# A change to a kernel

A Trainium2 kernel in raw Bass. Each change is traced through the code before it is run; then its result is given, and at the end why.

## The inputs

From the reference program:

~~~python
kernel_name = 'mk_gnn_resnorm_d2_gnn_r8_989f23'
~~~

The reference program's inputs, by name, type and shape:

~~~text
x: float32 [12500, 64]
src: int32 [400000]
dst: int32 [400000]
edge_attr_64: float32 [400000, 64]
L0_gnn_W1_l: float32 [64, 64]
L0_gnn_b1_l: float32 [64]
L0_gnn_W1_r: float32 [64, 64]
L0_gnn_W2_l: float32 [64, 64]
L0_gnn_b2_l: float32 [64]
L0_gnn_W2_r: float32 [64, 64]
L1_gnn_Wq: float32 [64, 64]
L1_gnn_bq: float32 [64]
L1_gnn_Wk: float32 [64, 64]
L1_gnn_bk: float32 [64]
L1_gnn_We: float32 [64, 64]
L1_gnn_be: float32 [64]
L1_gnn_Wv: float32 [64, 64]
L1_gnn_bv: float32 [64]
~~~

## The kernel

This version passes the check below. Parts that the changes do not touch are left out, as marked.

~~~python
from contextlib import ExitStack
import numpy as np
import concourse.bass as bass
from concourse import mybir
F32 = mybir.dt.float32
BF16 = mybir.dt.bfloat16
F16 = mybir.dt.float16
I32 = mybir.dt.int32
ALU = mybir.AluOpType
ACT = mybir.ActivationFunctionType
AX = mybir.AxisListType.X
ENG = mybir.EngineType
P = 128
D = 64
HEADS = 4
HD = D // HEADS
K = 5
# ... lines 18 to 23 stand in the diff
EE_A, EE_B = 3, 2
AHEAD = 2
SUM_SLOTS = SLOTS - 1
BEHIND = 2
FREE = SLOTS - 1
QUERIES = 3
W = 10
# ... lines 31 to 33 left out
def program(nc, x, edges, dst, W1l, b1, W1r, W2l, b2, W2r, Wq, bq, Wk, bk, We, be, Wv, bv, edge_attr, out):
    N = x.shape[0]
    E = dst.shape[0]
    NB = -(-N // P)
# ... lines 38 to 40 left out
    G = E // GE
    TURNS = G // SLOTS
# ... lines 43 to 47 left out
    GC = TURNS
    GS = G - GC
    SUM_RING = SUBS * SUM_SLOTS
    ROWS = SUBS * W
    HALF = NB // 2
# ... lines 53 to 56 left out
    h_rows = nc.dram_tensor("h_rows", (NB * P, D), F32, kind="Internal").ap()
    kv_rows = nc.dram_tensor("kv_rows", (NB * P, 2 * D), F32, kind="Internal").ap()
    ee_rows = nc.dram_tensor("ee_rows", (G, P, K * D), F32, kind="Internal").ap()
    be_dram = nc.dram_tensor("be_dram", (SPLIT, D), BF16, kind="Internal").ap()
    span_dram = nc.dram_tensor("span_dram", (4, TURNS, SLOTS), I32, kind="Internal").ap()
    with ExitStack() as ctx:
        def sb(name, shape, dt):
            return ctx.enter_context(nc.sbuf_tensor(name, shape, dt))
        def psum(name, shape, dt=F32):
            return ctx.enter_context(nc.psum_tensor(name, shape, dt))
        def sem(name):
            return ctx.enter_context(nc.semaphore(name))
# ... lines 69 to 72 left out
        degree = sb("degree", [P, NB], F32)
        src_ids = sb("src_ids", [P, RING, K], I32)
        dst_ids = sb("dst_ids", [P, (G + AHEAD) * K], I32)
# ... lines 76 to 82 stand in the diff
        attr = sums_space[:, 0:at].rearrange("p (i f) -> p i f", i=EE_A)
        edge_space = sb("edge_space", [P, max(tiles_b, SLOTS) * K * D], F32)
        ee_out = (sums_space[:, at:at + tiles_a * K * D].rearrange("p (i f) -> p i f", i=tiles_a),
# ... lines 86 to 92 left out
        hot = sb("hot", [P, SLOTS, K, P], BF16)
        attention_space = sb("attention_space", [P, K * P // 2 + K * D], F32)
        kqe = attention_space[:, K * P // 2:].rearrange("p (k f) -> p k f", k=K)
        attrT = sb("attrT", [P, PAIRS, P], F32)
        score = sb("score", [P, K * HEADS], F32)
        clipped = sb("clipped", [P, K * HEADS], F32)
# ... lines 99 to 113 stand in the diff
            part = late[:, spare_at[0] - count:spare_at[0]]
            return part if dt == F32 else part.bitcast(dt)
        place, pair, offset, beyond = (spare(SUBS * K) for _ in range(4))
        place_i, block_i, ring_src = (spare(SUBS * K, I32) for _ in range(3))
        outside = spare(2 * K).rearrange("p (m k) -> p m k", m=2)
# ... lines 119 to 124 stand in the diff
        after_h = node_h[:].rearrange("p b f -> p (b f)")
        hot32 = after_h[:, 0:SLOTS * K * P].rearrange("p (u k n) -> p u k n", u=SLOTS, k=K)
        at = SLOTS * K * P
# ... lines 128 to 135 left out
        hotT = after_h[:, at:at + SLOTS * K * P // 2].bitcast(BF16).rearrange("p (u k e) -> p u k e", u=SLOTS, k=K)
        at += SLOTS * K * P // 2
# ... lines 138 to 144 stand in the diff
        mid = between[:, CH * 4 * D:CH * 5 * D].rearrange("p (i f) -> p i f", i=CH)
        assert 2 * D == P and CH * 5 * D <= K * NB * W // 2
        total = sb("total", [P, 2, CH], F32)
        raw_queries = message[:].rearrange("p u k d -> p (u k d)")[:, 0:3 * CH * D].rearrange("p (a i f) -> p a i f", a=3, i=CH)
        assert 3 * CH <= SLOTS * K
# ... lines 150 to 156 stand in the diff
        unit = sb("unit", [P, 1], F32)
        assert 10 * D <= CH * 2 * D
        w_in = stage[0:D].rearrange("p i f -> p (i f)")[:, 0:10 * D].rearrange("p (w f) -> p w f", w=10)
        w1 = sb("w1", [P, D], F32)
        w2 = sb("w2", [P, D], F32)
# ... lines 162 to 173 stand in the diff
            "p (r e) -> p r e", r=SLOTS)
        later = node_h[0:1].rearrange("p b f -> p (b f)")
        srow = later[:, 0:3 * (G + 1)].rearrange("p (m g) -> p m g", m=3)
        at = 3 * (G + 1)
        irow = later[:, at:at + 4 * G].bitcast(I32).rearrange("p (m g) -> p m g", m=4)
        at += 4 * G
        before = later[:, at:at + G + 1].bitcast(I32)
# ... lines 181 to 185 left out
        crow = later[:, at:at + 8 * (GC + 1)].rearrange("p (m g) -> p m g", m=8)
        at += 8 * (GC + 1)
# ... lines 188 to 194 stand in the diff
        assert GS + 8 + GC <= K * P // 2 + K * D
        ps_sum = psum("ps_sum", [P, 512])
        ps_t = psum("ps_t", [P, 1024])
        ps_e = psum("ps_e", [P, 512])
        ps_hot32 = psum("ps_hot32", [P, 512])
        ps_q = psum("ps_q", [P, 512])
        ps_kv = psum("ps_kv", [P, 1024])
# ... lines 202 to 210 stand in the diff
                      ps_kv[:, 512:512 + SUBS * (D + 1)].rearrange("p (s f) -> p s f", s=SUBS))
        numbers = ps_t[:, 512:1024].bitcast(F16)[:, 0:NB * W]
# ... lines 213 to 220 left out
        assert sum(count for _, count, _ in kvq_parts) == CH
# ... lines 222 to 248 left out
        be_ready, be_stored, be_landed = sem("be_ready"), sem("be_stored"), sem("be_landed")
# ... lines 250 to 254 left out
        def hold(engine):
            engine.nop(nofuse=True)
        class Pass:
            def __init__(self, name):
                self.got = [sem(f"{name}_got{u}") for u in range(SLOTS)]
                self.hot = sem(f"{name}_hot")
                self.summed = sem(f"{name}_summed")
# ... lines 262 to 268 stand in the diff
                        sem(f"{name}_o_{n}") for n in ("got", "hot", "summed", "added", "step"))
                    self.number = sem(f"{name}_number")
                else:
# ... lines 272 to 279 left out
                    self.message = sem("att_message")
# ... lines 281 to 298 left out
        sum_x, sum_h, att, extra = Pass("sx"), Pass("sh"), Pass("att"), Extra()
# ... lines 300 to 316 left out
        def sum_words(engine, turn, ahead, n):
            _, words = nc.values_load_multi_w_load_instructions(
                sum_table[0:1, bass.ds(turn * SUM_SLOTS + (BEHIND + 1 - ahead), n)],
                engines=[engine], min_val=0, max_val=2**31 - 1,
                skip_runtime_bounds_check_because="any word is one of the table's, which are not negative")
            return [(w & 65535, (w >> 16) & 127, w >> 23) for w in words]
# ... lines 323 to 335 left out
        beyond_at = {3 * s + SLOTS: s for s in range(SUBS)}
# ... lines 337 to 339 left out
        def block_at(b):
            return nc.s_assert_within(
                b, 0, NB - 1, skip_runtime_bounds_check_because="blocks come from destinations below N, by the table")
# ... lines 343 to 345 left out
        def _(sp):
# ... lines 347 to 406 left out
            def feed_attention(p):
# ... lines 408 to 413 left out
                def products(t, part):
                    first, end = PARTS[part]
                    sp.wait_ge(p.message, t * SLOTS + end)
                    sp.dma_start(ee_in[:, first:end].rearrange("p u k f -> p u (k f)"),
                                 ee_v[:, bass.ds(t * SLOTS + first, end - first), :]).then_inc(p.ee[part], 16)
# ... lines 419 to 432 left out
                with sp.Fori(0, BIG - 1) as T:
                    for j in range(SUBS):
                        turn(T * SUBS + j, SLOTS)
                        for part, (_, end) in enumerate(PARTS):
                            if j + 1 == end:
                                load_sources(part, T + 1, 2 * (2 * BIG + T + 1) + part, SLOTS, 0)
                with sp.Fori(TURNS - SUBS, TURNS - 2) as t:
                    turn(t, SLOTS)
# ... lines 441 to 447 stand in the diff
            load_sources(1, 0, 1, SUM_SLOTS, GC)
            sp.wait_ge(dst_in, 16 * 3)
# ... lines 450 to 455 left out
            with sp.Fori(0, CHUNKS - 1) as c:
                sp.wait_ge(d_end.normed, c + 1)
                sp.dma_start(out_full[:, bass.ds(c * CH, CH), :], node_x[:, bass.ds(c * CH, CH), D:2 * D]).then_inc(d_end.stored, 16)
# ... lines 459 to 463 left out
        def _(pool):
            nc.gpsimd.memset(ident[:], 0.0).then_inc(idents, 1)
# ... lines 466 to 478 left out
            def gather(p, through, phase, table_rows, into, width):
                def row_gather(into_slot, ids, got):
                    nc.gpsimd.indirect_dma_start(
                        out=into_slot, out_offset=None, in_=table_rows, in_offset=bass.IndirectOffsetOnAxis(ap=ids, axis=0),
                    ).then_inc(got, 16)
                def beyond_windows(T, j):
                    skipped, _, _, some = counted_words(ENG.Pool, T * SUBS + j, 1)[0]
                    with pool.If(some):
                        pool.wait_ge(p.number, T * NUMBERS + NUMBERS)
# ... lines 488 to 494 stand in the diff
                            if j == first:
                                pool.wait_ge(ids_in, T * (16 * len(PARTS)) + 16 * (phase * BIG * len(PARTS) + part + 1))
                        for u in range(slots):
                            at = j * slots + u
                            if not (first_slots_free and at < SLOTS):
                                pool.wait_ge(through, T * (SUBS * slots) + at + 1)
                                hold(pool)
                            if phase < 2 and at in beyond_at:
                                if first_slots_free and at == min(beyond_at):
                                    pool.wait_ge(table_ready, 1)
                                beyond_windows(T, beyond_at[at])
                            for k in range(K):
                                row_gather(into[:, at % SLOTS, k, 0:width], src_ids[:, at, k:k + 1], p.got[at % SLOTS])
                if phase == 2:
                    with pool.Fori(0, BIG) as T:
                        ring(T, False, SLOTS)
                elif phase:
                    with pool.Fori(0, BIG) as T:
                        ring(T, False, SUM_SLOTS)
                else:
                    ring(0, True, SUM_SLOTS)
                    with pool.Fori(1, BIG) as T:
                        ring(T, False, SUM_SLOTS)
# ... lines 518 to 521 left out
            def split_queries(c):
                raw, rest = raw_queries[:, c % 2], raw_queries[:, 2]
                into = node_q[:, c * CH:(c + 1) * CH, :]
                pool.wait_ge(d_kvq.read, c + 1)
                nc.gpsimd.tensor_copy(into[:, :, 0:D], raw).then_inc(split_step, 1)
                pool.wait_ge(split_step, 3 * c + 1)
                nc.gpsimd.tensor_tensor(rest, raw, into[:, :, 0:D], ALU.subtract).then_inc(split_step, 1)
                pool.wait_ge(split_step, 3 * c + 2)
                nc.gpsimd.tensor_copy(into[:, :, D:2 * D], rest).then_inc(split_step, 1)
# ... lines 531 to 539 stand in the diff
                    split_queries(c - 1)
            split_queries(CHUNKS - 1)
            pool.wait_ge(d_kvq.stored, 16 * CHUNKS)
# ... lines 543 to 546 left out
        def _(pe):
# ... lines 548 to 552 left out
            for i in range(3):
                last = nc.tensor.transpose(ps_t[0:D, 512 + i * D:512 + (i + 1) * D], w_in[:, 4 + i, :], ident[0:D, 0:D])
            last.then_inc(wT, 1)
# ... lines 556 to 564 stand in the diff
                pe.wait_ge(attr_in, landed)
                pe.wait_ge(ee_copied, e + 1)
                for pair in range(PAIRS):
                    tp = nc.tensor.transpose(ps_t[:, pair * P:(pair + 1) * P], attr[:, i, pair * P:(pair + 1) * P], ident[:])
                tp.then_inc(ee_turned, 1)
            def edge_products(e):
                pe.wait_ge(ee_copied, e + 2)
                nc.tensor.matmul(ps_e[:, 0:PAIRS * P], ones16[:], be_parts[:].rearrange("p i d -> p (i d)"), start=True, stop=False)
                for pair in range(PAIRS):
                    mm = nc.tensor.matmul(ps_e[:, pair * P:(pair + 1) * P], attrT[:, pair, :], we2[:],
                                          start=False, stop=(pair == PAIRS - 1))
                mm.then_inc(ee_made, 1)
            def sum_pairs(p, phase, first_e, per, nodes, width, rows_there, there):
                assert per < SUM_SLOTS
                def count_tile(T, s, k):
# ... lines 580 to 583 left out
                    for half, bank in enumerate(ps_counts):
                        mm = nc.tensor.matmul(bank, place_hot[:, k, :], pair_hot[:, k, half * HALF * W:(half + 1) * HALF * W],
                                              start=(k == 0), stop=(k == K - 1))
                    mm.then_inc(p.counted, 1)
                def count_rows(T, first, end):
# ... lines 589 to 591 left out
                    for b in range(first, end):
                        mm = nc.tensor.matmul(ps_rows[:, 0:width], counts[:, b, :], nodes[:, b, D:D + width],
                                              start=(b == 0), stop=(b == NB - 1))
                    if end == NB:
                        mm.then_inc(p.rows, 1)
                def sum_windows(T):
                    pe.wait_ge(p.row_hot, T + 1)
                    for to, one_hots in zip(ps_windows, row_hots):
                        for s in range(SUBS):
                            mm = nc.tensor.matmul(to[:, s, 0:width], one_hots[0:ROWS, s, :], rows[0:ROWS, 0:width], start=True, stop=True)
                    mm.then_inc(p.row_summed, 1)
                def sum_beyond(T, s):
                    skipped, _, _, some = counted_words(ENG.PE, T * SUBS + s, 1)[0]
                    with pe.If(some):
                        pe.wait_ge(p.o_got, skipped * (16 * K) + 16 * K)
                        hold(pe)
                        with pe.Fori(0, NB) as b:
                            n = skipped * NB + b
# ... lines 610 to 616 stand in the diff
                        words = sum_words(ENG.PE, t, 0, SUM_SLOTS)
                        for u in range(SUM_SLOTS):
# ... lines 619 to 628 stand in the diff
                                count_rows(T, *blocks_at[at])
                            with pe.If(more):
                                with pe.Fori(0, more) as i:
                                    n = before + i
# ... lines 633 to 639 stand in the diff
                                edge_products(t * per + (first_e + made_at[per].index(u)))
                            if u in turned_at[per]:
                                i = turned_at[per].index(u)
                                turn_attr(i, t * per + (first_e + i), t * 16 + 16 * (phase * TURNS + 1))
                    sum_windows(T)
            def turn_blocks(nodes, c, first, end, bank, done, columns_of=slice(None)):
                for i in range(first, end):
                    tp = nc.tensor.transpose(bank[:, (i - first) * P:(i - first + 1) * P], nodes[:, c * CH + i, columns_of], ident[:])
                tp.then_inc(done, 1)
            def layer_one(d):
                def turn(c):
                    pe.wait_ge(d.meant, c + 1)
                    for half, (first, end, bank) in enumerate(one_banks[c % 2]):
                        if c >= 2:
                            pe.wait_ge(d.copied, 2 * (c - 2) + half + 1)
                        turn_blocks(node_x, c, first, end, bank, d.turned)
                def multiply(c):
                    to = one_products[c % 2]
# ... lines 658 to 660 left out
                    for i in range(CH):
                        mm = nc.tensor.matmul(to[:, i * D:(i + 1) * D], turned_rows[c % 2][:, i, :], w1[:], start=True, stop=True)
                    mm.then_inc(d.product, 1)
# ... lines 664 to 668 left out
            def layer_two(d, kvq):
                def turn(kind, c):
# ... lines 671 to 674 left out
                    for half, (first, end) in enumerate(HALVES):
                        at, bank = two_use(kind, c, half)
# ... lines 677 to 682 left out
                def multiply(c):
# ... lines 684 to 686 left out
                    for i in range(CH):
                        mm = nc.tensor.matmul(ps_q[:, i * D:(i + 1) * D], stageT[:, i, :], w2[:], start=True, stop=True)
                    mm.then_inc(d.product, 1)
                def keys_values_queries(c):
# ... lines 691 to 695 left out
                    for first, count, to in kvq_parts:
                        for i in range(count):
                            mm = nc.tensor.matmul(to[:, i * 3 * D:(i + 1) * 3 * D], stage[0:D + 1, first + i, :], wkvq[:],
                                                  start=True, stop=True)
                    mm.then_inc(kvq.product, 1)
# ... lines 701 to 711 left out
            def query_rows(to, turned, block_rows):
                for k in range(K):
                    for s in range(SPLIT):
                        mm = nc.tensor.matmul(to[:, k * D:(k + 1) * D], turned[:, k, :], block_rows[:, s * D:(s + 1) * D],
                                              start=False, stop=False)
# ... lines 717 to 723 stand in the diff
                    with pe.Fori(0, more) as j:
                        pe.wait_ge(x.hot_c, before + j + 1)
                        query_rows(ps_query[u], hotT_x, q_block_x).then_inc(x.query, 1)
                nc.tensor.matmul(ps_query[u][:, 0:1], ones16[:], zeros16[:, 0:1], start=False, stop=True).then_inc(p.query, 1)
            def sum_messages(to, one_hots, messages):
                for k in range(K):
                    mm = nc.tensor.matmul(to, one_hots[:, k, :], messages[:, k, :], start=(k == 0), stop=(k == K - 1))
                return mm
            def extra_sums(x, word, u):
                before, first, more = word
                with pe.If(more):
                    with pe.Fori(0, more) as j:
                        pe.wait_ge(x.hot32, before + j + 1)
                        sum_messages(ps_extra, hot32_x, message[:, u]).then_inc(x.summed, 1)
            def attend(p, x):
                def turn(t, last):
                    words = group_words(ENG.PE, t, 1, SLOTS + QUERIES + 1)
                    for u in range(SLOTS):
                        g = t * SLOTS + u
                        of = (u - 1) % SLOTS
                        pe.wait_ge(p.message, g + SLOTS)
                        sum_messages(ps_node[(u + QUERIES) % SLOTS], hot32[:, of], message[:, of])
                        extra_sums(x, words[u], of)
                        if not (last and u + QUERIES >= SLOTS):
# ... lines 748 to 753 stand in the diff
                with pe.Fori(0, TURNS - 1) as t:
                    turn(t, False)
                turn(TURNS - 1, True)
                pe.wait_ge(p.message, G + SLOTS)
                sum_messages(ps_node[QUERIES], hot32[:, SLOTS - 1], message[:, SLOTS - 1]).then_inc(p.summed, 1)
# ... lines 759 to 767 left out
        def _(act):
# ... lines 769 to 816 left out
            def edge_tiles(p, first_e, per, parts_before):
# ... lines 818 to 824 left out
                def copy_tile(e):
                    act.wait_ge(ee_turned, e + 1)
                    act.wait_ge(ee_made, e + 1)
                    nc.scalar.copy(attrT[:], ps_t[:, 0:PAIRS * P].rearrange("p (i j) -> p i j", i=PAIRS)).then_inc(ee_copied, 1)
                def copy_products(e, into):
# ... lines 830 to 840 stand in the diff
                                if u in made_at[per]:
                                    made = made_at[per].index(u)
# ... lines 843 to 850 left out
                        nc.scalar.dma_start(ee_v[:, bass.ds(T * (SUBS * per) + (first_e + first * per), (end - first) * per), :],
                                            ee_out[part][:, 0:(end - first) * per, :]).then_inc(ee_stored, 16)
# ... lines 853 to 859 left out
            def block_edges(apart, into, ids, b, done, count, ready):
                nc.scalar.activation(apart, ids, ACT.Square, bias=opposite[:, bass.ds(b, 1)]).then_inc(done, 1)
                act.wait_ge(done, count)
                nc.scalar.activation(into, apart.rearrange("n (e k) -> n k e", k=K), ACT.Relu, bias=unit[:], scale=-1.0).then_inc(ready, 1)
            def block_queries(into, b):
                nc.scalar.copy(into.rearrange("p (a f) -> p a f", a=1), node_q[:, bass.ds(b, 1), :])
            def prepare(g, turn, u, word):
                before, first, more = word
# ... lines 868 to 892 left out
            words = group_words(ENG.Activation, 0, 0, QUERIES + 1)
# ... lines 894 to 905 left out
        def _(dve):
# ... lines 907 to 915 left out
            v.engine_nop().then_inc(att.scored, 1)
            v.engine_nop().then_inc(ee_stored, 16)
            for s in (ee_copied, ee_made, sum_x.x_added, sum_h.x_added):
                v.engine_nop().then_inc(s, 1)
# ... lines 920 to 925 stand in the diff
                    v.engine_nop().then_inc(p.counted, 1)
                for one in (p.copied, p.rows, p.o_added):
                    v.engine_nop().then_inc(one, 1)
            for _ in range(SLOTS - 1):
                v.engine_nop().then_inc(att.message, 1)
            v.memset(node_x[:, FULL, :], 0.0).then_inc(consts, 1)
# ... lines 932 to 944 stand in the diff
            v.tensor_reduce(span[:, 2, :], dst_all, AX, ALU.min)
            st.link(v.tensor_reduce(span[:, 4, :], dst_all, AX, ALU.max))
            st.link(v.tensor_tensor(span[:, 3, :], span[:, 4, :], span[:, 2, :], ALU.subtract))
# ... lines 948 to 950 left out
            v.tensor_tensor(span[:, 0, :], span[:, 4, :], span[:, 1, :], ALU.subtract)
            st.link(v.tensor_single_scalar(span[:, 1, :], span[:, 1, :], 16, ALU.logical_shift_left))
# ... lines 953 to 959 stand in the diff
            st.link(v.tensor_copy(be_split[:, 1, :], be_row[:, 1, :]))
            v.tensor_tensor(be_split[:, 2, :], be_row[:, 1, :], be_split[:, 1, :], ALU.subtract).then_inc(be_ready, 1)
# ... lines 962 to 969 left out
            v.engine_nop().then_inc(w_ready, 1)
# ... lines 971 to 999 left out
            v.tensor_copy(window, ps_e[:, 0:2 * GC].rearrange("p (m g) -> p m g", m=2)).then_inc(table_ready, 1)
# ... lines 1001 to 1008 left out
            def one_hot(g, b, into):
                return v.scalar_tensor_tensor(into, dst_ids[:, bass.ds(g * K, K)].rearrange("p (k o) -> p k o", o=1).to_broadcast([P, K, P]),
                                              base[:, bass.ds(b, 1)], columns.rearrange("p (o n) -> p o n", o=1).to_broadcast([P, K, P]),
                                              ALU.subtract, ALU.is_equal)
            def add_rows(b, sums, nodes, count_edges):
                if count_edges:
# ... lines 1015 to 1020 stand in the diff
                                       ALU.subtract, ALU.is_equal).then_inc(ready, 1)
            def ring_numbers(p, T):
# ... lines 1023 to 1037 left out
            def pair_hots(p, T, s, k):
# ... lines 1039 to 1041 left out
                v.tensor_scalar(pair_hot[:, k, :], numbers, pair[:, at:at + 1], None, ALU.is_equal).then_inc(p.pair_hot, 1)
            def beyond_window(p, T, s, nodes, count_edges):
                skipped, _, _, some = counted_words(ENG.DVE, T * SUBS + s, 1)[0]
                with dve.If(some):
                    v.tensor_scalar(outside[:, 0, :], pair[:, s * K:(s + 1) * K], 4096.0, -1e6, ALU.is_lt, ALU.mult).then_inc(p.o_step, 1)
                    dve.wait_ge(p.o_step, skipped * 2 + 1)
                    v.tensor_tensor(outside[:, 1, :], outside[:, 0, :], dst_ids[:, bass.ds(T * (SUBS * K) + s * K, K)], ALU.add).then_inc(p.o_step, 1)
                    dve.wait_ge(p.o_step, skipped * 2 + 2)
# ... lines 1050 to 1060 stand in the diff
                width = D + 1 if count_edges else D
                dve.wait_ge(p.rows, T + 2)
                v.tensor_copy(rows[0:ROWS, 0:width], ps_rows[:, 0:width])
# ... lines 1064 to 1068 left out
                for g, word in zip(range(SUM_RING - BEHIND, SUM_RING), last_words):
                    dve.wait_ge(p.summed, T * SUM_RING + (g + FREE + 1))
# ... lines 1071 to 1078 left out
            def further(p, word, g, nodes, count_edges):
                before, first, more = word
                with dve.If(more):
                    with dve.Fori(0, more) as j:
                        n = before + j
# ... lines 1084 to 1104 stand in the diff
                            further(p, words[u + 1], g - BEHIND, nodes, count_edges)
                        if at - BEHIND in beyond_at:
                            beyond_window(p, T, beyond_at[at - BEHIND], nodes, count_edges)
                        if at % 2:
# ... lines 1109 to 1114 stand in the diff
            def sum_pairs(p, nodes, count_edges, destinations_follow):
                for sums in ps_main[2:]:
                    v.memset(sums, 0.0)
# ... lines 1118 to 1132 left out
                words = sum_words(ENG.DVE, TURNS, BEHIND, BEHIND)
                dve.wait_ge(p.hot, GS + BEHIND)
                add_two(p, words, 2, GS // 2 + 1, nodes, count_edges).then_inc(p.added, 1)
                dve.wait_ge(p.added, GS // 2 + 2)
            def mean(c, d, nodes):
                sums = nodes[:, c * CH:(c + 1) * CH, 0:D]
# ... lines 1139 to 1183 left out
            for c in range(CHUNKS):
                z = node_x[:, c * CH:(c + 1) * CH, D:2 * D]
                dve.wait_ge(d_two.product, c + 1)
                v.tensor_tensor(z, z, products_in(ps_q), ALU.add).then_inc(d_two.read, 1)
# ... lines 1188 to 1195 left out
            queries(CHUNKS - 1)
            st.link(v.tensor_copy(columns, iota[:]))
# ... lines 1198 to 1203 stand in the diff
            def score_edges(s, u, g):
                s.link(v.tensor_tensor(kq, kv[:, u, :, 0:D], ps_query[u][:, 0:K * D].rearrange("p (k f) -> p k f", k=K), ALU.mult))
# ... lines 1206 to 1209 left out
            def weigh(u, g):
                dve.wait_ge(p.weight, g + 1)
                v.tensor_tensor(
                    message[:, u].rearrange("p k (h f) -> p k h f", h=HEADS),
                    kv[:, u, :, D:2 * D].rearrange("p k (h f) -> p k h f", h=HEADS),
                    weight.rearrange("p (k h o) -> p k h o", k=K, o=1).to_broadcast([P, K, HEADS, HD]), ALU.mult).then_inc(p.message, 1)
            def add_sums(b, sums):
                nodes = node_x[:, bass.ds(block_at(b), 1), D:2 * D]
                return v.tensor_tensor(nodes, nodes, sums.rearrange("p (o f) -> p o f", o=1), ALU.add)
            def extra_sums(word, g):
                before, first, more = word
                with dve.If(more):
                    with dve.Fori(0, more) as j:
                        n = before + j
                        b = block_at(first + j + 1)
                        one_hot(nc.s_assert_within(g, 0, G - 1, skip_runtime_bounds_check_because="the table's first words are 0"), b, hot32_x).then_inc(x.hot32, 1)
                        dve.wait_ge(x.added, n + 1)
                        dve.wait_ge(x.summed, n + 1)
                        add_sums(b, ps_extra).then_inc(x.added, 1)
            def score_turn(t, last):
                words = group_words(ENG.DVE, t, QUERIES + 1, QUERIES + 1 + SLOTS + 1)
# ... lines 1231 to 1269 left out
def kernel(**inputs):
# ... lines 1271 to 1281 left out
    for n, a in arrays.items():
        a = np.ascontiguousarray(a)
        feeds[f"in_{n}"] = a
        args.append(nc.dram_tensor(f"in_{n}", a.shape, mybir.dt.from_np(a.dtype), kind="ExternalInput").ap())
    shape = tuple(np.asarray(inputs["x"]).shape)
    args.append(nc.dram_tensor("out_0", shape, F32, kind="ExternalOutput").ap())
# ... lines 1288 to 1290 left out
~~~

## The check

Each version is built for the chip and then run in the instruction-level simulator with its race detector on. The run must end, and the outputs must be finite and agree with the reference within bounds. A version can fail by a data race, a semaphore race, a deadlock, NaN or inf, wrong values, a read of memory that it has not written, or a refusal by the build. The simulator fills memory that was never written with NaN and refuses most reads of bytes that still belong to an earlier tile.

## Change 1, to the kernel above

~~~diff
--- before.py
+++ after.py
@@ -18,6 +18,8 @@
 SLOTS = 5
 SPLIT = 3
 ROW = SPLIT * D
+PARTED = ROW + 2
+PART_SLOTS = 4
 PAIRS = -(-K // 2)
 CH = 7
 SUBS = 5
@@ -76,7 +78,16 @@
         counted_src = sb("counted_src", [P, GC * K], I32)
         kv = sb("kv", [P, SLOTS, K, 2 * D], F32)
         kv_space = kv[:].rearrange("p u k f -> p (u k f)")
-        sum_rows = kv_space[:, 0:(SLOTS + 1) * K * (D + 1)].rearrange("p (u k f) -> p u k f", u=SLOTS + 1, k=K)
+        sum_rows = kv_space[:, 0:SLOTS * K * D].rearrange("p (u k f) -> p u k f", u=SLOTS, k=K)
+        at = SLOTS * K * D
+        part = K * PARTED // 2
+        parts_space = [kv_space[:, at + i * part:at + (i + 1) * part] for i in range(PART_SLOTS - 1)]
+        at += (PART_SLOTS - 1) * part
+        parts_space.append(sb("row_parts", [P, part], F32)[:])
+        row_parts = [space.bitcast(BF16).rearrange("p (k f) -> p k f", k=K) for space in parts_space]
+        added_parts = kv_space[:, at:at + 2 * D].rearrange("p (i f) -> p i f", i=2)
+        assert at + 2 * D <= SLOTS * K * 2 * D and SUM_RING % PART_SLOTS == 0
+        further_parts = sb("further_parts", [P, 1, D], F32)[:]
         tiles_a, tiles_b = ((end - first) * EE_A for first, end in PARTS)
         sums_space = node_q[:].rearrange("p b f -> p (b f)").bitcast(F32)
         at = EE_A * 2 * PAIRS * D
@@ -99,15 +110,13 @@
         message = sb("message", [P, SLOTS, K, D], F32)
         def as_hots(tile, first):
             return tile[:, first:first + K * P].rearrange("p (k n) -> p k n", k=K)
-        early, late = hot[:].rearrange("p u k n -> p (u k n)").bitcast(F32), message[:].rearrange("p u k d -> p (u k d)")
-        sum_hot = (as_hots(early, 0), as_hots(early, K * P), as_hots(late, 0), as_hots(late, K * P))
-        sum_hot_x = as_hots(kv_space, (SLOTS + 1) * K * (D + 1))
-        assert (SLOTS + 1) * K * (D + 1) + K * P <= SLOTS * K * 2 * D
-        place_hot = early[:, 2 * K * P:].bitcast(BF16).rearrange("p (k n) -> p k n", k=K)
+        late = message[:].rearrange("p u k d -> p (u k d)")
+        sum_hot = tuple(hot[:, i] for i in range(4))
+        place_hot = hot[:, 4]
         between = sb("between", [P, K * NB * W // 2], F32)
         pair_hot = between[:].bitcast(BF16).rearrange("p (k n) -> p k n", k=K)
         row_hots = (as_hots(between, 0), as_hots(between, K * P))
-        spare_at = [2 * K * P]
+        spare_at = [0]
         def spare(count, dt=F32):
             spare_at[0] += count
             assert spare_at[0] <= SLOTS * K * D
@@ -119,6 +128,9 @@
         row_place = spare(3 * SUBS).rearrange("p (m s) -> p m s", m=3)
         row_node = spare(SUBS)
         rows = spare(D + 1)
+        beyond_rows = spare(K * (D + 1)).rearrange("p (k f) -> p k f", k=K)
+        beyond_hot = spare(K * P).rearrange("p (k n) -> p k n", k=K)
+        sum_hot_x = spare(K * P // 2, BF16).rearrange("p (k n) -> p k n", k=K)
         at = EE_A * 2 * PAIRS * D + tiles_a * K * D + NB * ROWS
         window = sums_space[:, at:at + 2 * GC].rearrange("p (m g) -> p m g", m=2)
         assert at + 2 * GC <= NB * ROW // 2
@@ -138,7 +150,9 @@
         q_block = after_h[:, at:at + SLOTS * ROW // 2].bitcast(BF16).rearrange("p (u f) -> p u f", u=SLOTS)
         at += SLOTS * ROW // 2
         apart, apart_x = after_h[:, at:at + K * P], after_h[:, at + K * P:at + 2 * K * P]
-        assert at + 2 * K * P <= NB * 2 * D
+        at += 2 * K * P
+        zeros16 = after_h[:, at:at + K * D // 2].bitcast(BF16)
+        assert at + K * D // 2 <= NB * 2 * D
         squares = after_h[:, NB * D:].rearrange("p (b f) -> p b f", b=NB)
         stage = between[:, 0:CH * 2 * D].rearrange("p (i f) -> p i f", i=CH)
         stageT = between[:, CH * 2 * D:CH * 4 * D].rearrange("p (i f) -> p i f", i=CH)
@@ -150,7 +164,6 @@
         var = sb("var", [P, NB], F32)
         std = sb("std", [P, NB], F32)
         ident = sb("ident", [P, P], F32)
-        ident16 = sb("ident16", [P, P], BF16)
         iota = sb("iota", [P, P], BF16)
         base = sb("base", [P, NB], F32)
         opposite = sb("opposite", [P, NB], F32)
@@ -162,12 +175,9 @@
         wkvq = sb("wkvq", [D + 1, 3 * D], F32)
         we2 = sb("we2", [P, 2 * D], F32)
         be_parts = sb("be_parts", [P, 2 * PAIRS, D], BF16)
-        be_row = sb("be_row", [1, 2, D], F32)
-        be_split = sb("be_split", [1, SPLIT, D], BF16)
         ones16 = sb("ones16", [P, P], BF16)
         unused = sb("unused", [P, 1], F32)
         zero = sb("zero", [P, 1], F32)
-        zeros16 = sb("zeros16", [P, K * D], BF16)
         bias = sb("bias", [P, 2, D], F32)
         span = sb("span", [TURNS, 5, SLOTS], I32)
         dst_all = node_h[0:TURNS].rearrange("p b f -> p (b f)").bitcast(I32)[:, 0:SLOTS * GE].rearrange(
@@ -188,7 +198,11 @@
         crow_i = later[:, at:at + 2 * GC].bitcast(I32).rearrange("p (m g) -> p m g", m=2)
         at += 2 * GC
         window_row = later[:, at:at + 2 * GC].rearrange("p (m g) -> p m g", m=2)
-        assert at + 2 * GC <= NB * 2 * D
+        at += 2 * GC
+        be_row = later[:, at:at + 2 * D].rearrange("p (i f) -> p i f", i=2)
+        at += 2 * D
+        be_split = later[:, at:at + ROW // 2].bitcast(BF16).rearrange("p (s f) -> p s f", s=SPLIT)
+        assert at + ROW // 2 <= NB * 2 * D
         table = sb("table", [1, G + QUERIES + 8], I32)
         tables = attention_space[0:1].bitcast(I32)
         sum_table, counted_table = tables[:, 0:GS + 8], tables[:, GS + 8:GS + 8 + GC]
@@ -202,9 +216,11 @@
         ps_query = (ps_q, ps_kv[:, 512:1024], ps_e, ps_kv[:, 0:512], ps_sum)
         ps_node = [bank[:, K * D:(K + 1) * D] for bank in ps_query]
         assert len(ps_query) == SLOTS and QUERIES + 1 < SLOTS
-        ps_main = [bank[:, half * (D + 1):(half + 1) * (D + 1)] for bank in (ps_sum, ps_q) for half in range(2)]
+        ps_pairs = [bank[:, 0:2 * PARTED].rearrange("p (i f) -> p i f", i=2) for bank in (ps_sum, ps_q)]
+        ps_main = [pair[:, half, :] for pair in ps_pairs for half in range(2)]
         ps_extra = ps_hot32[:, 0:D]
-        ps_further = ps_hot32[:, 0:D + 1]
+        ps_further = ps_hot32[:, 0:PARTED]
+        ps_beyond = ps_hot32[:, 0:D + 1]
         ps_rows = ps_kv[0:ROWS, 0:D + 1]
         ps_counts = (ps_kv[:, 0:HALF * W], ps_kv[:, 512:512 + HALF * W])
         ps_windows = (ps_kv[:, 0:SUBS * (D + 1)].rearrange("p (s f) -> p s f", s=SUBS),
@@ -262,7 +278,10 @@
                 self.step = sem(f"{name}_step")
                 self.added = sem(f"{name}_added")
                 if name != "att":
-                    self.x_hot, self.x_summed, self.x_added = (sem(f"{name}_x_{n}") for n in ("hot", "summed", "added"))
+                    self.high, self.middle, self.rest, self.split = (sem(f"{name}_{n}") for n in ("high", "middle", "rest", "split"))
+                    self.x_hot, self.x_summed, self.x_joined, self.x_added = (
+                        sem(f"{name}_x_{n}") for n in ("hot", "summed", "joined", "added"))
+                    self.joined = sem(f"{name}_joined")
                     self.pair_hot, self.counted, self.copied = (sem(f"{name}_{n}") for n in ("pair_hot", "counted", "copied"))
                     self.rows, self.row_hot, self.row_summed = (sem(f"{name}_{n}") for n in ("rows", "row_hot", "row_summed"))
                     self.o_got, self.o_hot, self.o_summed, self.o_added, self.o_step = (
@@ -441,7 +460,7 @@
                 turn(TURNS - 2, SLOTS - QUERIES)
             load_edges(0)
             sp.wait_ge(be_ready, 1)
-            sp.dma_start(be_dram.rearrange("s d -> (s d)").rearrange("(o f) -> o f", o=1), be_split[:].rearrange("o s d -> o (s d)")).then_inc(be_stored, 16)
+            sp.dma_start(be_dram.rearrange("s d -> (s d)").rearrange("(o f) -> o f", o=1), be_split.rearrange("o s d -> o (s d)")).then_inc(be_stored, 16)
             sp.wait_ge(be_stored, 16)
             for i in range(2 * PAIRS):
                 sp.dma_start(be_parts[0:SPLIT, i, :], be_dram).then_inc(be_landed, 16)
@@ -488,7 +507,7 @@
                         pool.wait_ge(p.o_added, skipped * NB + 1)
                         hold(pool)
                         for k in range(K):
-                            row_gather(into[:, SLOTS, k, 0:width], ring_src[:, j * K + k:j * K + k + 1], p.o_got)
+                            row_gather(beyond_rows[:, k, 0:width], ring_src[:, j * K + k:j * K + k + 1], p.o_got)
                 def ring(T, first_slots_free, slots):
                     for j in range(SUBS):
                         for part, (first, _) in enumerate(PARTS):
@@ -531,9 +550,9 @@
                 pool.wait_ge(split_step, 3 * c + 3)
                 nc.gpsimd.tensor_tensor(into[:, :, 2 * D:], rest, into[:, :, D:2 * D], ALU.subtract).then_inc(split_done, 1)
                 pool.wait_ge(split_done, c + 1)
-            gather(sum_x, sum_x.summed, 0, x, sum_rows, D)
+            gather(sum_x, sum_x.split, 0, x, sum_rows, D)
             pool.wait_ge(d_one.stored, 16 * CHUNKS)
-            gather(sum_h, sum_h.summed, 1, h_rows, sum_rows, D)
+            gather(sum_h, sum_h.split, 1, h_rows, sum_rows, D)
             for c in range(CHUNKS):
                 scale(c, d_two)
                 if c > 0:
@@ -556,9 +575,9 @@
             pe.wait_ge(w_ready, 1)
             pe.wait_ge(windows_ready, 1)
             nc.tensor.matmul(ps_e[:, 0:2 * GC], srow[:, 0, 0:P], window_row.rearrange("p m g -> p (m g)"), start=True, stop=True).then_inc(windows_spread, 1)
-            def sum_group(to, one_hots, u, done):
+            def sum_group(to, one_hots, rows_of, width, done):
                 for k in range(K):
-                    mm = nc.tensor.matmul(to[:, 0:D + 1], one_hots[:, k, :], sum_rows[:, u, k, :],
+                    mm = nc.tensor.matmul(to[:, 0:width], one_hots[:, k, :], rows_of[:, k, 0:width],
                                           start=(k == 0), stop=(k == K - 1))
                 mm.then_inc(done, 1)
             def turn_attr(i, e, landed):
@@ -610,7 +629,7 @@
                             pe.wait_ge(p.o_added, n + 1)
                             pe.wait_ge(p.o_hot, n + 1)
                             hold(pe)
-                            sum_group(ps_further, sum_hot_x, SLOTS, p.o_summed)
+                            sum_group(ps_beyond, beyond_hot, beyond_rows, D + 1, p.o_summed)
                 with pe.Fori(0, BIG) as T:
                     for j in range(SUBS):
                         t = T * SUBS + j
@@ -619,10 +638,11 @@
                             at = j * SUM_SLOTS + u
                             before, first, more = words[u]
                             g = t * SUM_SLOTS + u
-                            pe.wait_ge(p.got[at % SLOTS], (T * (SUM_RING // SLOTS) + at // SLOTS) * (16 * K) + 16 * K)
-                            pe.wait_ge(p.hot, g + (1 if at % 2 else 2))
+                            pe.wait_ge(p.split, g + SLOTS + 1)
+                            if at % 2 == 0:
+                                pe.wait_ge(p.hot, g + 2)
                             hold(pe)
-                            sum_group(ps_main[at % 4], sum_hot[at % 4], at % SLOTS, p.summed)
+                            sum_group(ps_main[at % 4], sum_hot[at % 4], row_parts[at % PART_SLOTS], ROW + 1 if width > D else ROW, p.summed)
                             for s, k in tiles_at.get(at, []):
                                 count_tile(T, s, k)
                             if at in blocks_at:
@@ -633,7 +653,7 @@
                                     pe.wait_ge(p.x_added, n + 1)
                                     pe.wait_ge(p.x_hot, n + 1)
                                     hold(pe)
-                                    sum_group(ps_further, sum_hot_x, at % SLOTS, p.x_summed)
+                                    sum_group(ps_further, sum_hot_x, row_parts[at % PART_SLOTS], ROW + 1 if width > D else ROW, p.x_summed)
                             if at in beyond_at:
                                 sum_beyond(T, beyond_at[at])
                             if u in made_at[per]:
@@ -717,7 +737,7 @@
                 return mm
             def queries(p, x, g, u, word):
                 pe.wait_ge(p.hot_c, g + 1)
-                nc.tensor.matmul(ps_query[u][:, 0:K * D], ones16[:], zeros16[:], start=True, stop=False)
+                nc.tensor.matmul(ps_query[u][:, 0:K * D], ones16[:], zeros16, start=True, stop=False)
                 query_rows(ps_query[u], hotT[:, u], q_block[:, u])
                 before, first, more = word
                 with pe.If(more):
@@ -748,6 +768,7 @@
                             pe.wait_ge(p.scored, g + 1)
                             queries(p, x, g + QUERIES, (u + QUERIES) % SLOTS, words[u + QUERIES + 1])
                 words = group_words(ENG.PE, 0, 0, QUERIES)
+                pe.wait_ge(p.message, SLOTS)
                 for g in range(QUERIES):
                     nc.tensor.matmul(ps_node[g], ones16[:], zeros16[:, 0:D], start=True, stop=True)
                     queries(p, x, g, g, words[g])
@@ -830,11 +851,25 @@
                     act.wait_ge(ee_made, e + 2)
                     hold(act)
                     return nc.scalar.copy(into, ps_e[:, 0:K * D].rearrange("p (o f) -> p o f", o=1))
+                def split_rows(T, at):
+                    u, g = at % SLOTS, T * SUM_RING + at
+                    into = row_parts[at % PART_SLOTS]
+                    act.wait_ge(p.got[u], (T * (SUM_RING // SLOTS) + at // SLOTS) * (16 * K) + 16 * K)
+                    act.wait_ge(p.summed, g + 1)
+                    hold(act)
+                    nc.scalar.copy(into[:, :, 0:D], sum_rows[:, u]).then_inc(p.high, 1)
+                    act.wait_ge(p.rest, g + 1)
+                    hold(act)
+                    nc.scalar.copy(into[:, :, D:2 * D], sum_rows[:, u]).then_inc(p.middle, 1)
                 with act.Fori(0, BIG) as T:
                     for part, (first, end) in enumerate(PARTS):
                         for j in range(first, end):
                             for u in range(SUM_SLOTS):
                                 at = j * SUM_SLOTS + u
+                                if at == 0:
+                                    split_rows(T, 0)
+                                if at + 1 < SUM_RING:
+                                    split_rows(T, at + 1)
                                 e = T * (SUBS * per) + (first_e + j * per)
                                 if at in copied_at:
                                     copy_counts(T, copied_at[at])
@@ -920,6 +955,8 @@
             v.engine_nop().then_inc(extra.added, 1)
             v.engine_nop().then_inc(extra.query, 1)
             for p in (sum_x, sum_h):
+                for _ in range(SLOTS):
+                    v.engine_nop().then_inc(p.split, 1)
                 for _ in range(FREE):
                     v.engine_nop().then_inc(p.summed, 1)
                 for _ in range(K):
@@ -932,13 +969,14 @@
             v.memset(node_x[:, 0:FULL, 0:D], 0.0)
             v.memset(degree[:], 0.0)
             v.memset(node_x1[:, :, 2 * D:], 1.0)
-            v.memset(sum_rows[:, :, :, D:D + 1], 1.0)
+            for tile in row_parts:
+                v.memset(tile[:, :, ROW:], 1.0)
+            v.memset(beyond_rows[:, :, D:], 1.0)
             v.memset(zero[:], 0.0)
             v.memset(unit[:], 1.0)
             v.memset(attr[:, :, K * D:], 0.0)
             v.memset(we2[:], 0.0)
             v.memset(ones16[:], 1.0)
-            v.memset(zeros16[:], 0.0)
             v.memset(be_parts[:], 0.0)
             st.link(v.memset(table[:], 0))
             dve.wait_ge(dst_landed, 32)
@@ -953,7 +991,6 @@
             st.link(v.tensor_single_scalar(span[:, 4, :], span[:, 0, :], 23, ALU.logical_shift_left))
             v.tensor_tensor(span[:, 1, :], span[:, 1, :], span[:, 4, :], ALU.bitwise_or).then_inc(span_ready, 1)
             dve.wait_ge(idents, 7)
-            v.tensor_copy(ident16[:], ident[:])
             dve.wait_ge(w_landed, 16 * 15)
             st.link(v.tensor_copy(be_split[:, 0, :], be_row[:, 0, :]))
             st.link(v.tensor_tensor(be_row[:, 1, :], be_row[:, 0, :], be_split[:, 0, :], ALU.subtract))
@@ -1015,6 +1052,12 @@
                     v.tensor_tensor(degree[:, bass.ds(b, 1)], degree[:, bass.ds(b, 1)], sums[:, D:D + 1], ALU.add)
                 return v.tensor_tensor(nodes[:, bass.ds(b, 1), 0:D], nodes[:, bass.ds(b, 1), 0:D],
                                        sums[:, 0:D].rearrange("p (o f) -> p o f", o=1), ALU.add)
+            def join_parts(sums, joined):
+                return v.tensor_reduce(joined, sums[:, :, 0:ROW].rearrange("p i (s f) -> p i f s", s=SPLIT), AX, ALU.add)
+            def add_joined(b, joined, degrees, nodes, count_edges):
+                if count_edges:
+                    v.tensor_tensor(degree[:, bass.ds(b, 1)], degree[:, bass.ds(b, 1)], degrees, ALU.add)
+                return v.tensor_tensor(nodes[:, bass.ds(b, 1), 0:D], nodes[:, bass.ds(b, 1), 0:D], joined, ALU.add)
             def sum_one_hots(g, b, into, ready):
                 v.scalar_tensor_tensor(into, dst_ids[:, bass.ds((g + GC) * K, K)].rearrange("p (k o) -> p k o", o=1).to_broadcast([P, K, P]),
                                        base[:, bass.ds(b, 1)], sum_columns.rearrange("p (o n) -> p o n", o=1).to_broadcast([P, K, P]),
@@ -1050,11 +1093,11 @@
                     hold(dve)
                     with dve.Fori(0, NB) as b:
                         n = skipped * NB + b
-                        v.scalar_tensor_tensor(sum_hot_x, outside[:, 1, :].rearrange("p (k o) -> p k o", o=1).to_broadcast([P, K, P]),
+                        v.scalar_tensor_tensor(beyond_hot, outside[:, 1, :].rearrange("p (k o) -> p k o", o=1).to_broadcast([P, K, P]),
                                                base[:, bass.ds(b, 1)], sum_columns.rearrange("p (o n) -> p o n", o=1).to_broadcast([P, K, P]),
                                                ALU.subtract, ALU.is_equal).then_inc(p.o_hot, 1)
                         dve.wait_ge(p.o_summed, n + 1)
-                        add_rows(b, ps_further, nodes, count_edges).then_inc(p.o_added, 1)
+                        add_rows(b, ps_beyond, nodes, count_edges).then_inc(p.o_added, 1)
                         dve.wait_ge(p.o_added, n + 2)
                         hold(dve)
             def add_windows(p, T, words, last_words, nodes, count_edges):
@@ -1084,21 +1127,38 @@
                         b = block_at(first + j + 1)
                         sum_one_hots(g, b, sum_hot_x, p.x_hot)
                         dve.wait_ge(p.x_summed, n + 1)
-                        add_rows(b, ps_further, nodes, count_edges).then_inc(p.x_added, 1)
+                        join_parts(ps_further.rearrange("p (i f) -> p i f", i=1), further_parts).then_inc(p.x_joined, 1)
+                        dve.wait_ge(p.x_joined, n + 1)
+                        add_joined(b, further_parts, ps_further[:, ROW:ROW + 1], nodes, count_edges).then_inc(p.x_added, 1)
                         dve.wait_ge(p.x_added, n + 2)
                         hold(dve)
             def add_two(p, words, at, n, nodes, count_edges):
-                add_rows(block_at(words[0][1]), ps_main[at % 4], nodes, count_edges).then_inc(p.added, 1)
+                pair = ps_pairs[at % 4 // 2]
+                join_parts(pair, added_parts).then_inc(p.joined, 1)
+                dve.wait_ge(p.joined, n)
+                add_joined(block_at(words[0][1]), added_parts[:, 0:1], pair[:, 0, ROW:ROW + 1], nodes, count_edges).then_inc(p.added, 1)
                 dve.wait_ge(p.added, n)
-                return add_rows(block_at(words[1][1]), ps_main[at % 4 + 1], nodes, count_edges)
+                return add_joined(block_at(words[1][1]), added_parts[:, 1:2], pair[:, 1, ROW:ROW + 1], nodes, count_edges)
+            def rest_of_rows(p, T, at):
+                dve.wait_ge(p.high, T * SUM_RING + (at + 1))
+                rows_of = sum_rows[:, at % SLOTS]
+                v.tensor_tensor(rows_of, rows_of, row_parts[at % PART_SLOTS][:, :, 0:D], ALU.subtract).then_inc(p.rest, 1)
+            def low_parts(p, T, at):
+                dve.wait_ge(p.middle, T * SUM_RING + (at + 1))
+                into = row_parts[at % PART_SLOTS]
+                v.tensor_tensor(into[:, :, 2 * D:ROW], sum_rows[:, at % SLOTS], into[:, :, D:2 * D], ALU.subtract).then_inc(p.split, 1)
             def sum_ring(p, T, nodes, count_edges):
+                rest_of_rows(p, T, 0)
                 ring_numbers(p, T)
+                low_parts(p, T, 0)
                 for j in range(SUBS):
                     t = T * SUBS + j
                     words = sum_words(ENG.DVE, t, BEHIND + 1, SUM_SLOTS + 2 * BEHIND + 1)
                     for u in range(SUM_SLOTS):
                         at = j * SUM_SLOTS + u
                         g = t * SUM_SLOTS + u
+                        if at + 1 < SUM_RING:
+                            rest_of_rows(p, T, at + 1)
                         if at >= BEHIND:
                             dve.wait_ge(p.summed, g + (FREE + 1 - BEHIND))
                             hold(dve)
@@ -1109,6 +1169,8 @@
                             dve.wait_ge(p.hot, g + 1)
                             add_two(p, words[u:u + 2], at - 3, T * (SUM_RING // 2) + at // 2 + 1, nodes, count_edges)
                         sum_one_hots(g + BEHIND, block_at(words[u + 2 * BEHIND + 1][1]), sum_hot[(at + BEHIND) % 4], p.hot)
+                        if at + 1 < SUM_RING:
+                            low_parts(p, T, at + 1)
                         for s, k in tiles_at.get(at + 1, []):
                             pair_hots(p, T, s, k)
                 add_windows(p, T, counted_words(ENG.DVE, T * SUBS, SUBS), words[SUM_SLOTS + 1:SUM_SLOTS + BEHIND + 1], nodes, count_edges)
@@ -1198,6 +1260,7 @@
             dve.wait_ge(split_done, CHUNKS)
             dve.wait_ge(d_kvq.stored, 16 * CHUNKS)
             hold(dve)
+            v.memset(zeros16, 0.0)
             v.memset(message[:, SLOTS - 1], 0.0)
             v.memset(hot32[:, SLOTS - 1], 0.0).then_inc(att.message, 1)
             p, x = att, extra
~~~

### Trace

1. The diff, in order.
- Constants PARTED=194 and PART_SLOTS=4.
- kv_space is recarved: sum_rows (5 slots, D wide), three row_parts, added_parts. A fourth row_parts and further_parts are new tensors.
- sum_hot becomes bf16 in `hot`, and place_hot is now written `hot[:, 4]`. Spares restart at 0 in `message`, with beyond_rows, beyond_hot and sum_hot_x added.
- zeros16 moves into node_h. ident16 is dropped. be_row and be_split move into partition 0 of node_h.
- PSUM: ps_pairs, wider ps_main and ps_further, new ps_beyond.
- Semaphores high, middle, rest, split, joined and x_joined are added.
- The SP be_dram store uses the new view, and Pool's gathers wait on `split`.
- PE sum_group takes rows and width, and waits on `split` and, at even `at`, on `hot`.
- ACT gains split_rows. DVE gains the pre-increments, memsets, joins, rest_of_rows and low_parts, and a late zeros16 memset. PE waits on `message` before using it.

2. Sizes. kv holds 5·5·128=3200 words. sum_rows takes 1600, three parts take 3·485=1455 (3055), and added_parts takes 128 (3183). That fits. SUM_RING=20 divides by 4. Spares: 100+75+10+15+5+65=270, then 325+640+320 gives 1555 of 1600. ps_pairs uses 388 of 512 columns in one bank. New tensors cost 1940+256 bytes and removed ones 256+512+384+640, a growth of 404 bytes; the full total cannot be formed. be_row's offset in node_h depends on left-out lines and on G, so its relation to dst_all stays unread.

3. PSUM accumulation. Halves 0 and 1 of a pair share a bank, and each group's k=0 matmul has start=True. The Trainium skill's PSUM page says this clears bits over the bank but not data. Half 0 is complete before half 1 starts, so its data stands. `v.memset(sums, 0.0)` over ps_main[2:] covers both halves that the first add_two reads (at=1, -2%4=2, pair 1).

4. Does PE overwrite a pair while DVE joins it? At at=5 DVE adds groups 2 and 3, then makes one-hots for group 7, giving hot=8. PE group 6 waits hot≥8. Group 7, odd, has no wait of its own, but group 6's wait already covered it. Closed.

5. Gather against split. `split` starts at 5. The gather for group 5 waits split≥6, which is group 0's low_parts, so slot 0 is free. PE group g waits split≥g+6, likewise g's own low_parts. That follows `middle`, which follows `high`, so all three parts and the ones column are written. Joined: n=T·10+at//2+1, one join per odd `at`, the last being GS//2+1. Counts agree.

6. Can ACT overwrite row_parts[g%4] while PE still runs the further sum of group g-4? `act.wait_ge(p.summed, g + 1)` with 4 pre-increments proves only the main sum of g-4. The `rest` of g-1 comes in DVE iteration g-2, before further(g-4). Any protection must therefore come from ACT's interleaved edge work, which waits for PE. That coupling needs tracing both ways.

7. The edge pipeline's positions. PE, per group: main sum, counts, `if more` further sum, beyond, `edge_products`, then `turn_attr`. Product e waits ee_copied≥e+2, with one pre-increment, so ACT's copy_tile(e) must be done. copy_tile(e) does `act.wait_ge(ee_turned, e + 1)`, so turn_attr(e) must be done. Both use the same t and the list index, and products precede turns within one u. Hence each tile's turned u is strictly below its made u. With EE_A=3 tiles and SUM_SLOTS=4, the only lists that fit are turned at 0,1,2 and made at 1,2,3. ACT's product copies are keyed by `if u in made_at[per]:` and its tile copies by u in turned_at[per]; the body is partly left out, but PE's product in group `at` needs copy_tile by then.

8. Where each engine sits when a group has `more`>0. Take sum_x, T=0, group 1 (u=1), more=1.
- PE does the main sum of group 1, then waits `pe.wait_ge(p.x_hot, n + 1)`. turn_attr of tile 1 (u=1) comes after that in program order.
- DVE makes that x_hot in `further(p, words[u + 1], g - BEHIND, ...)`, for g-2=1, so in iteration at=3. The new first act of iteration 3 is `rest_of_rows(p, T, at + 1)`, which waits high≥5, for group 4.
- ACT produces high 5 in `split_rows(T, at + 1)` of its iteration at=3. Its iteration 1 (u=1, turned index 1) comes before and has copy_tile(1), waiting ee_turned≥2.
- ee_turned reaches 2 only by PE's turn at group 1, which is behind the further sum.

So PE waits for DVE, DVE for ACT, ACT for PE.

9. Could ACT do copy_tile(1) after split_rows(4)? The split is issued at the start of iteration 3, while PE's product 1 sits in group 2. Moving the copy behind iteration 2 contradicts the key u in turned_at[3]=(0,1,2), which gives tile 1 at u=1. If copy_products(0) also waits in iteration 1 for PE's group 1 product, the block comes even sooner: that product too stands behind further(1). Before the change ACT had no split_rows and DVE no wait on `high`, so DVE reached further(1) freely.

10. Does the stall need rare data? A group has one base block, and `more` counts further 128-node blocks its destinations enter. `CH * 5 * D <= K * NB * W // 2` gives 2240≤25·NB, so NB≥90. Summing with one main block per group points to destinations in near-sorted order, which crosses roughly 90 block borders; any inside a summed group sets more≥1. A crossing in a group with u=0, 1 or 2 closes the cycle in the middle of a ring; about three quarters of crossings qualify. For general `at`: further(at-1) sits in DVE iteration at+1, behind high(at+2) from ACT iteration at+1, while ACT iteration at-1 waits for PE's turn in group at-1. The same cycle.

11. Remaining places. ps_beyond and ps_further share a bank, but PE's order with x_hot and o_hot separates them. zeros16's memset precedes DVE's increment of att.message, and PE now waits `p.message, SLOTS` (4 pre-increments plus that one). Closed.

12. Weighing. The reuse question of step 6 is masked by the same coupling that blocks. The cycle does not depend on timing, only on a group crossing a block border, which the data should hold many times in the first pass. The forecast is a hang in sum_x; what could spare it is the left-out ACT body or data without crossings.

Verdict before the run: it deadlocks (chance of passing: 13 in 100).

### Result

The version deadlocked.

~~~text
DeadlockException: Deadlock detected!
simulate(): machine quiescent with 6 timeline(s) still parked — deadlock:
  Core 0: DVE waits for ACT, ACT waits for PE, PE waits for DVE.
  The program has branches, so an instruction said to be still to come may never run.
  Core 0: DVE is stuck at I-10392 (TensorTensor, kernel.py:1145): sx_high (Sem134) is 3 and must be >= 4. ACT I-8220 (TensorCopy, kernel.py:860) adds 1 on each pass of its loop, and ACT is stuck in that loop at I-8252; 19 more instructions would add to it.
  Core 0: ACT is stuck at I-8252 (EventSemaphore, just before kernel.py:853): ee_made (Sem122) is 1 and must be >= 2. PE I-3539 (Matmult, kernel.py:593) would add 1, but comes 13 instructions after I-3523, where PE is stuck; 24 more instructions would add to it.
  Core 0: PE is stuck at I-3523 (EventSemaphore, just before kernel.py:580): sx_x_hot (Sem138) is 0 and must be >= 1. DVE I-10406 (TensorScalarPtr, kernel.py:1062) would add 1, but comes 10 instructions after I-10392, where DVE is stuck; 39 more instructions would add to it.
  Core 0: SP is stuck at I-19748 (FusedRegOps, just before kernel.py:396): ee_turned (Sem120) is 1 and must be >= 3. PE I-3481 (Matmult, kernel.py:587) adds 1 on each pass of its loop, and PE is stuck in that loop at I-3523; 24 more instructions would add to it.
  Core 0: PL is stuck at I-1123 (EventSemaphore, just before kernel.py:331): sx_split (Sem137) is 8 and must be >= 9. DVE I-10250 (TensorTensor, kernel.py:1149) adds 1 on each pass of its loop, and DVE is stuck in that loop at I-10392; 39 more instructions would add to it.
~~~

## Trying a fix

Steps 8 and 9 found the cycle, in its sooner form: DVE wants sx_high 4, ACT wants ee_made 2, PE wants sx_x_hot 1. This repair needs both orders: PE edge work before the further and beyond sums, and DVE's next `rest_of_rows` after serving both.

~~~diff
--- before.py
+++ after.py
@@ -648,4 +648,9 @@
                             if at in blocks_at:
                                 count_rows(T, *blocks_at[at])
+                            if u in made_at[per]:
+                                edge_products(t * per + (first_e + made_at[per].index(u)))
+                            if u in turned_at[per]:
+                                i = turned_at[per].index(u)
+                                turn_attr(i, t * per + (first_e + i), t * 16 + 16 * (phase * TURNS + 1))
                             with pe.If(more):
                                 with pe.Fori(0, more) as i:
@@ -657,9 +662,4 @@
                             if at in beyond_at:
                                 sum_beyond(T, beyond_at[at])
-                            if u in made_at[per]:
-                                edge_products(t * per + (first_e + made_at[per].index(u)))
-                            if u in turned_at[per]:
-                                i = turned_at[per].index(u)
-                                turn_attr(i, t * per + (first_e + i), t * 16 + 16 * (phase * TURNS + 1))
                     sum_windows(T)
             def turn_blocks(nodes, c, first, end, bank, done, columns_of=slice(None)):
@@ -1158,6 +1158,4 @@
                         at = j * SUM_SLOTS + u
                         g = t * SUM_SLOTS + u
-                        if at + 1 < SUM_RING:
-                            rest_of_rows(p, T, at + 1)
                         if at >= BEHIND:
                             dve.wait_ge(p.summed, g + (FREE + 1 - BEHIND))
@@ -1166,4 +1164,6 @@
                         if at - BEHIND in beyond_at:
                             beyond_window(p, T, beyond_at[at - BEHIND], nodes, count_edges)
+                        if at + 1 < SUM_RING:
+                            rest_of_rows(p, T, at + 1)
                         if at % 2:
                             dve.wait_ge(p.hot, g + 1)
~~~

Serving further(h) now needs splits only through h+2, whose ACT iteration needs PE edge work through group h, now issued before the wait. `rest` of h+3 follows further(h), so `split_rows` of h+4 cannot overwrite parts still read. Totals and counts stay the same. The left-out ACT body and `copy_counts` positions could hold another cycle, and later phases, including the moved `zeros16`, have not yet run. Passing is more likely than not. Chance of passing: 74 in 100.

The patched version passed the check.

The run confirms that the cycle is gone in both sum passes; the patched version was not run on a chip. The patch cures the fault and covers `sum_beyond` too. It gives up the early start of `rest_of_rows`, which now follows DVE's wait on `summed` and its `further` and `beyond_window` work. That this repair needs both orders rests on the code: no run tested either hunk alone.

## Why change 1 failed

The deciding rule comes from the code and the message: each engine passes its waits in program order, so a product behind a conditional wait is late for everyone that the product serves. The Trainium skill's hang page names unsatisfiable semaphore waits as a cause of hangs, so a chip would hang too (not run).

The base kernel had the same PE order, but DVE waited for no ACT split there, so it always reached `further`.

The trace in hindsight. The forecast was right, and the cause is the reported one. Step 9 decided it: "If copy_products(0) also waits in iteration 1" is what the message shows. Step 8's stopping points, high ≥5 and ACT on ee_turned ≥2, are not reached: the run stops at high ≥4 and ee_made ≥2. Step 10 is right that a group with u=0, 1 or 2 closes the cycle, but its "about three quarters" is false: under step 7's positions u=3 closes too in the middle of a ring, because ACT iteration 3 needs the product that stands behind further(3). Steps 7 to 9 inferred unprinted tile positions; step 10's near-sorted destinations were a guess. Step 6's reuse doubt is not settled by the failing run. The patched version lacks it: `rest` of g-1 now follows further(g-4) on DVE, and ACT waits for that `rest` before it splits group g.

To carry over. When a change makes one engine wait, at the head of each trip, on a stage in another engine, trace what that engine's earlier trips wait for and whether a third engine supplies it only after a conditional block that the first engine serves some trips late.
